# A change to a kernel

A Trainium2 kernel in raw Bass. Each change is traced through the code before it is run; then its result is given, and at the end why.

## The inputs

From the reference program:

~~~python
kernel_name = 'mk_vit_tower_cls_d2_tok_img1024_r4_108501'
~~~

The reference program's inputs, by name, type and shape:

~~~text
x: float32 [8, 1, 512, 256]
cls_tok: float32 [1, 1, 256]
L0_tok_w_qkv: float32 [768, 256]
L0_tok_b_qkv: float32 [768]
L0_tok_w_out: float32 [256, 256]
L0_tok_b_out: float32 [256]
L0_attn_W_alpha_w: float32 [256, 256]
L0_attn_W_alpha_b: float32 [256]
L0_attn_W_B_w: float32 [256, 256]
L0_attn_W_B_b: float32 [256]
L0_attn_W_C_w: float32 [256, 256]
L0_attn_W_C_b: float32 [256]
L0_attn_D_param: float32 [256]
L0_attn_ln_w: float32 [256]
L0_attn_ln_b: float32 [256]
L0_ffn_w1: float32 [1024, 256]
L0_ffn_conv_w: float32 [1024, 1, 3]
L0_ffn_conv_b: float32 [1024]
L0_ffn_w2: float32 [256, 1024]
L1_attn_W_in: float32 [1024, 256]
L1_attn_conv_w: float32 [512, 1, 4]
L1_attn_conv_b: float32 [512]
L1_attn_A_log: float32 [512, 16]
L1_attn_W_dt: float32 [512, 64]
L1_attn_b_dt: float32 [512]
L1_attn_W_B: float32 [16, 256]
L1_attn_W_C: float32 [16, 256]
L1_attn_W_out: float32 [256, 512]
L1_ffn_w_gate: float32 [1024, 256]
L1_ffn_w_up: float32 [1024, 256]
L1_ffn_w_down: float32 [256, 1024]
~~~

## The kernel

This version passes the check below. Parts that the changes do not touch are left out, as marked.

~~~python
from contextlib import ExitStack
import numpy as np
import concourse.bass as bass
from concourse import mybir
F32 = mybir.dt.float32
BF16 = mybir.dt.bfloat16
ALU = mybir.AluOpType
ACT = mybir.ActivationFunctionType
AX_X = mybir.AxisListType.X
RMAX = bass.bass_isa.ReduceOp.max
RADD = bass.bass_isa.ReduceOp.add
B, S, D = 8, 512, 256
T = S + 1
P = 128
KT = D // P
H, HD = 16, 16
HG = 4
NG = H // HG
QT = S // P
HID = 1024
HT = HID // P
DI, NS, DTR = 512, 16, 64
DT = DI // P
PAIR = 2
TURNS = B // PAIR
EPS = 1e-5
QMAX = 127.0
ROUND = 1.5 * 2.0 ** 23
SPLIT = T // 2 + 1
BANK = 512
ROWS_MAX = 6 * HD
KROWS = ROWS_MAX + 3
Q_PARTS = (0, 0, 1, 0, 1, 2)
K_PARTS = (0, 1, 0, 2, 1, 0)
VEC = {}
# ... lines 36 to 41 left out
NVEC = _n
SETUP_POOL = 6
SETUP_DVE = 5 + 5 + 2 + 15 + 1
Q_STEPS = (3, 3, 4, 5)
def plan_fills():
    order = []
    def each(*names):
        for p in range(PAIR):
            order.extend((n, p) for n in names)
    def ln(q):
        each(f"mean{q}")
        each(f"var{q}")
# ... lines 54 to 72 left out
FILLS = {}
for _i, _f in enumerate(plan_fills()):
    FILLS[_f] = (_i % 4, _i // 4)
NFILL = [sum(1 for s, _ in FILLS.values() if s == k) for k in range(4)]
NGRP = PAIR * NG
HEADS = PAIR * H
LAG_ST, LAG_PV = 6, 10
STEPS = HEADS + LAG_PV
O_STEP = LAG_PV + H + 2
def plan_units():
    u = []
    for s in range(STEPS):
        if s >= HG and s % HG == 0 and s <= HEADS:
            u.append(("M", s // HG - 1))
        if s < HEADS:
            u += [("S", s, t) for t in range(QT)]
        if s == O_STEP:
            u += [("O", 0, 0), ("O", 0, 1)]
    u += [("O", 1, 0), ("O", 1, 1)]
    return u
UNITS = {k: i for i, k in enumerate(plan_units())}
def build(nc, x, w, scratch, out):
    with ExitStack() as ctx:
        def sb(name, shape, dt=F32):
            return ctx.enter_context(nc.sbuf_tensor(name, shape, dt))
        sems = {}
        class Signal:
            def __init__(self, name, per):
                self.sem = ctx.enter_context(nc.semaphore(name))
                self.per, self.seen, self.name = per, 0, name
                sems[name] = self
            def by(self, ins, n=1):
                self.seen += n
                return ins.then_inc(self.sem, n)
            def wait(self, eng, k):
                assert 0 < k <= self.per, (self.name, k)
                eng.wait_ge(self.sem, k)
# ... lines 110 to 147 left out
        def big8(p, n):
            o = p * 2 * W8 + n * W8
            return big[:, o:o + W8].rearrange("p (c t) -> p c t", c=HT)
        def big_un(p):
            o = p * 2 * W8
            return big[:, o:o + KT * T].rearrange("p (c t) -> p c t", c=KT)
        def big_sq(p):
            o = p * 2 * W8 + KT * T
            return big[:, o:o + KT * T].rearrange("p (c t) -> p c t", c=KT)
        def big4(p, n):
            o = p * 2 * W8 + 2 * KT * T + n * DT * T
            return big[:, o:o + DT * T].rearrange("p (c t) -> p c t", c=DT)
        def mid2(p, n):
            o = p * 4 * DT * T + n * KT * T
            return mid[:, o:o + KT * T].rearrange("p (c t) -> p c t", c=KT)
        def mid1(p, n):
            o = p * 4 * DT * T + n * T
            return mid[:, o:o + T]
        def mid4(p, n):
            o = p * 4 * DT * T + n * DT * T
            return mid[:, o:o + DT * T].rearrange("p (c t) -> p c t", c=DT)
        def mid_bf(p, n, c):
            o = p * 4 * DT * T + n * KT * T
            return mid[:, o:o + c * T // 2 + c % 2].bitcast(BF16)[:, 0:c * T].rearrange("p (c t) -> p c t", c=c)
        W4 = DT * T
        def st(n, i):
            o = ((0, 2, 5)[n] + i % (2, 3, 2)[n]) * W4
            return big[:, o:o + W4].rearrange("p (c t) -> p c t", c=DT)
        def c_row(i):
            o = 7 * W4 + (i % 2) * T
            return big[:, o:o + T]
        psum = ctx.enter_context(nc.psum_tensor("psum", [P, 8 * BANK], F32))
        def slot(name, p, rows=P):
            s, _ = FILLS[name, p]
            o = s * 2 * BANK + BANK - SPLIT
            return psum[0:rows, o:o + T]
        def flat_slot(name, p):
            s, _ = FILLS[name, p]
            return psum[:, s * 2 * BANK:s * 2 * BANK + BANK]
        def unit(key):
            b = UNITS[key] % 3
            return psum[:, b * BANK:(b + 1) * BANK]
        def st_unit(v):
            o = (3 + 2 * (v % 2)) * BANK
            return psum[:, o:o + 2 * BANK].rearrange("p (k q) -> p k q", k=2)
        pv_bank = psum[:, 7 * BANK:8 * BANK]
        Y0 = 254
        y_psum = psum[:, Y0:Y0 + W4]
        Y_CUTS = [0] + [k * BANK - Y0 for k in range(1, 5)] + [W4]
        B0 = 6 * BANK - SPLIT
        b_psum = psum[:, B0:B0 + T]
        c_psum = psum[:, 7 * BANK:8 * BANK]
        turn_start = ctx.enter_context(nc.semaphore("turn_start"))
        pe_done, act_done, dve_done, pool_done = (
            ctx.enter_context(nc.semaphore(f"{n}_done")) for n in ("pe", "act", "dve", "pool"))
        weights_in = ctx.enter_context(nc.semaphore("weights_in"))
        raw_in = ctx.enter_context(nc.semaphore("raw_in"))
        setup_pool = ctx.enter_context(nc.semaphore("setup_pool"))
        setup_dve = ctx.enter_context(nc.semaphore("setup_dve"))
        setup_act = ctx.enter_context(nc.semaphore("setup_act"))
# ... lines 208 to 261 left out
        c_spread = Signal("c_spread", 2 * NS * PAIR)
        decay = Signal("decay", DT * NS * PAIR)
        c_copied = Signal("c_copied", 2 * NS * PAIR)
        b_used = Signal("b_used", NS * PAIR)
        scanned = Signal("scanned", NS * PAIR)
        hc_ready = Signal("hc_ready", NS * PAIR)
        y_summed = Signal("y_summed", NS * PAIR)
        gated = Signal("gated", PAIR)
        h3_ready = Signal("h3_ready", 2 * PAIR)
        g_deq = Signal("g_deq", HT * PAIR)
# ... lines 272 to 279 left out
        def col(name, k=0):
            return vec[:, VEC[name] + k:VEC[name] + k + 1]
        def chunks(name_ap):
            return ((0, SPLIT), (SPLIT, T))
        def q_of(q, p):
            return q * PAIR + p + 1
# ... lines 286 to 288 left out
        def q_step(q, p, n):
            return PAIR * sum(Q_STEPS[:q]) + p * Q_STEPS[q] + n
# ... lines 291 to 315 left out
        def wait_full(eng, name, p):
            s, n = FILLS[name, p]
            full[s].wait(eng, n + 1)
# ... lines 319 to 335 left out
                def store_parts(p):
                    qk_high.wait(sp, 4 * p + 4)
                    qk_rest.wait(sp, 3 * p + 3)
                    parts_stored[p].by(sp.dma_start(scratch[p].rearrange("c t p q -> p c t q"), parts), 16)
                def stack(p, t):
                    for dst, slots, t0 in ((q_stack, Q_PARTS, 0), (k_stack, K_PARTS, 2)):
                        for n, part in enumerate(slots):
                            stacked[p][t].by(sp.dma_start(
                                dst[HD * n:HD * n + HD, 8 * t:8 * t + 8, :],
                                scratch[p, part, t0 + t].rearrange("(h d) q -> d h q", d=HD)), 16)
                def stack_max(g):
                    unit_free.wait(sp, UNITS["M", g] + 1)
                    h0 = HG * (g % NG)
                    for c in range(3):
                        nm_stacked.by(sp.dma_start(q_stack[ROWS_MAX + c:ROWS_MAX + c + 1, h0:h0 + HG, :],
                                                   nm_rows[32 * c:32 * c + HG * QT, :]), 16)
# ... lines 352 to 372 left out
        def _(pe):
# ... lines 374 to 376 left out
            with pe.Fori(0, TURNS) as i:
                pe.wait_ge(turn_start, i + 1)
                pe.nop(nofuse=True)
                def slot_free(name, p):
                    s, n = FILLS[name, p]
                    if n:
                        sig, k = readers[in_slot[s, n - 1]]
                        sig.wait(pe, k)
                def fill(name, p, products, rows=P):
                    slot_free(name, p)
                    o = slot(name, p, rows)
                    for a, b in ((0, SPLIT), (SPLIT, T)):
                        for n, (lhs, rhs) in enumerate(products):
                            mm = nc.tensor.matmul(o[:, a:b], lhs, rhs[:, a:b], start=(n == 0),
                                                  stop=(n == len(products) - 1))
                    full[FILLS[name, p][0]].by(mm)
                def layer_norm(q, stream):
                    for p in range(PAIR):
                        if q == 1:
                            ln_normed.wait(pe, q_of(0, p))
                        elif q == 2:
                            h1_ready.wait(pe, 2 * p + 2)
                        elif q == 3:
                            h_ready.wait(pe, 2 * p + 2)
                        elif q == 4:
                            h3_ready.wait(pe, 2 * p + 2)
                        else:
                            cls_ready.wait(pe, p + 1)
                            unit_free.wait(pe, UNITS["O", p, 1] + 1)
                        fill(f"mean{q}", p, [(mean_w[:, :], stream(p)[:, k]) for k in range(KT)])
                    for p in range(PAIR):
                        ln_squared.wait(pe, q_of(q, p))
                        sq = big_sq(p) if q == 3 else mid2(p, 2)
                        fill(f"var{q}", p, [(mean_w[:, :], sq[:, k]) for k in range(KT)])
# ... lines 411 to 430 left out
                def unit_ready(key):
                    if UNITS[key] >= 3:
                        unit_free.wait(pe, UNITS[key] - 2)
                def scores(h):
                    if h % 8 == 0:
                        stacked[h // H][h % H // 8].wait(pe, 12 * 16)
                    for t in range(QT):
                        unit_ready(("S", h, t))
                        unit_full.by(nc.tensor.matmul(unit(("S", h, t)), q_stack[0:ROWS_MAX, h % H, t * P:(t + 1) * P],
                                                      k_stack[0:ROWS_MAX, h % H, :], start=True, stop=True))
                def shifted(h):
                    if h % HG == 0:
                        nm_stacked.wait(pe, 48 * (h // HG + 1))
                    for u in range(2):
                        v = 2 * h + u
                        if v >= 2:
                            probs_ready.wait(pe, v - 1)
                        for t in range(2):
                            k0 = (2 * u + t) * P
                            mm = nc.tensor.matmul(st_unit(v)[:, t], k_stack[0:KROWS, h % H, k0:k0 + P],
                                                  q_stack[0:KROWS, h % H, :], start=True, stop=True)
                        st_full.by(mm)
                def values(g, t):
                    if t == 0:
                        probs_ready.wait(pe, 2 * HG * (g + 1))
                        if g:
                            o_copied.wait(pe, g)
                    for j in range(HG):
                        mm = nc.tensor.matmul(pv_bank[32 * j:32 * j + 32, :], vaug[:, g // NG, t, HG * (g % NG) + j],
                                              probs[:, g % 2, j, t], start=(t == 0), stop=(t == QT - 1))
                    if t == QT - 1:
                        pv_done.by(mm)
                def project(p):
                    o_normed.wait(pe, NG * (p + 1))
                    for c in range(KT):
                        unit_ready(("O", p, c))
                        for g in range(NG):
                            mm = nc.tensor.matmul(unit(("O", p, c)), wo[:, g, c * P:(c + 1) * P], onorm[:, g],
                                                  start=(g == 0), stop=(g == NG - 1))
                        unit_full.by(mm)
                for s in range(STEPS):
                    if s >= HG and s % HG == 0 and s <= HEADS:
                        g = s // HG - 1
                        unit_ready(("M", g))
                        nm_done.wait(pe, 5 * (g + 1))
                        unit_full.by(nc.tensor.transpose(unit(("M", g))[0:96, 0:P // 2].bitcast(BF16), nm_parts[:, :],
                                                         identb[:, :]))
                    if s < HEADS:
                        scores(s)
                    if 0 <= s - LAG_ST < HEADS:
                        shifted(s - LAG_ST)
                    if s >= LAG_PV:
                        values((s - LAG_PV) // HG, (s - LAG_PV) % HG)
                    if s == O_STEP:
                        project(0)
                project(1)
                unit_free.wait(pe, len(UNITS))
                probs_ready.wait(pe, 2 * HG * NGRP)
                o_copied.wait(pe, NGRP)
                layer_norm(0, lambda p: hres[:, p])
                layer_norm(1, lambda p: mid2(p, 0))
                for p in range(PAIR):
                    affine.wait(pe, 2 * p + 2)
                    for name, wt in (("a", wa), ("u", wB)):
                        for c in range(KT):
                            fill(f"{name}{c}", p, [(wt[:, k, c * P:(c + 1) * P], mid2(p, 1)[:, k]) for k in range(KT)])
                for p in range(PAIR):
                    l0_scanned.wait(pe, p + 1)
                    for c in range(KT):
                        fill(f"c{c}", p, [(wC[:, k, c * P:(c + 1) * P], mid2(p, 5)[:, k]) for k in range(KT)])
                layer_norm(2, lambda p: hres[:, p])
                for p in range(PAIR):
                    q_ready.wait(pe, q_of(0, p))
                    for c in range(HT):
                        fill(f"f{c}", p, [(w1[:, k, c * P:(c + 1) * P], mid_bf(p, 1, 2)[:, k]) for k in range(KT)])
                for p in range(PAIR):
                    q_ready.wait(pe, q_of(1, p))
                    for c in range(KT):
                        fill(f"g{c}", p, [(w2[:, k, c * P:(c + 1) * P], mid_bf(p, 5, HT)[:, k]) for k in range(HT)])
                layer_norm(3, lambda p: hres[:, p])
                for p in range(PAIR):
                    ln_normed.wait(pe, q_of(3, p))
                    for c in range(DT):
                        fill(f"x{c}", p, [(wx[:, k, c * P:(c + 1) * P], big_un(p)[:, k]) for k in range(KT)])
                for p in range(PAIR):
                    for c in range(DT):
                        fill(f"z{c}", p, [(wz[:, k, c * P:(c + 1) * P], big_un(p)[:, k]) for k in range(KT)])
                for p in range(PAIR):
                    fill("bc", p, [(wbc[:, k], big_un(p)[:, k]) for k in range(KT)], rows=96)
                for p in range(PAIR):
                    for c in range(DT):
                        fill(f"d{c}", p, [(wdt[:, c * P:(c + 1) * P], big_un(p)[0:DTR, 0])])
                sp_pre.wait(pe, DT * PAIR)
                bc_split.wait(pe, 6 * PAIR)
                def spread_row(k, r, o0, a, b):
                    return nc.tensor.matmul(psum[:, o0:o0 + b - a], sel[:, r:r + 1].broadcast_to([96, P]),
                                            bcp[:, k // NS, a:b], start=True, stop=True)
                def spread_b(k):
                    if k:
                        b_used.wait(pe, k)
                    for a, b in ((0, SPLIT), (SPLIT, T)):
                        mm = spread_row(k, k % NS, B0 + a, a, b)
                    b_spread.by(mm)
                def spread_c(k, part):
                    if k or part:
                        c_copied.wait(pe, 2 * k + part)
                    a, b = ((0, SPLIT), (SPLIT, T))[part]
                    c_spread.by(spread_row(k, NS + k % NS, 7 * BANK, a, b))
                for k in range(2):
                    spread_b(k)
                    spread_c(k, 0)
                    spread_c(k, 1)
                for k in range(PAIR * NS):
                    n = k % NS
                    if k + 2 < PAIR * NS:
                        spread_b(k + 2)
                        spread_c(k + 2, 0)
                    hc_ready.wait(pe, k + 1)
                    if n == 0 and k:
                        gated.wait(pe, k // NS)
                    flat = st(2, n).rearrange("p c t -> p (c t)")
                    for m, (a, b) in enumerate(zip(Y_CUTS, Y_CUTS[1:])):
                        mm = nc.tensor.matmul(y_psum[:, a:b], ident[:, :], flat[:, a:b],
                                              start=(n == 0), stop=(n == NS - 1))
                        if m == 1 and k + 2 < PAIR * NS:
                            spread_c(k + 2, 1)
                    y_summed.by(mm)
                gated.wait(pe, PAIR)
                c_copied.wait(pe, 2 * NS * PAIR)
                b_used.wait(pe, NS * PAIR)
                for p in range(PAIR):
                    for c in range(KT):
                        fill(f"w{c}", p, [(wout[:, k, c * P:(c + 1) * P], mid4(p, 0)[:, k]) for k in range(DT)])
                layer_norm(4, lambda p: hres[:, p])
                for p in range(PAIR):
                    q_ready.wait(pe, q_of(2, p))
                    for c in range(HT):
                        for name, wt in (("G", wg), ("U", wu)):
                            fill(f"{name}{c}", p, [(wt[:, k, c * P:(c + 1) * P], mid_bf(p, 1, 2)[:, k]) for k in range(KT)])
                for p in range(PAIR):
                    q_ready.wait(pe, q_of(3, p))
                    for c in range(KT):
                        fill(f"y{c}", p, [(wd[:, k, c * P:(c + 1) * P], mid_bf(p, 5, HT)[:, k]) for k in range(HT)])
                for s in range(4):
                    full[s].wait(pe, NFILL[s])
                pe.drain().then_inc(pe_done, 1)
        @block.scalar
        def _(act):
            def run(o, a, func, **kw):
                return nc.scalar.activation(o, a, func, **kw)
            act.wait_ge(weights_in, 16 * n_plain)
            act.wait_ge(setup_dve, 1)
            run(aneg[:, :], vec[:, VEC["alog"]:VEC["alog"] + DT * NS], ACT.Exp).then_inc(setup_act, 1)
            act.wait_ge(setup_dve, SETUP_DVE)
            with act.Fori(0, TURNS) as i:
                act.wait_ge(turn_start, i + 1)
                act.nop(nofuse=True)
                def layer_norm(q):
                    for p in range(PAIR):
                        ln_centered.wait(act, q_of(q, p))
                        xc = big_un(p) if q == 3 else mid2(p, 1 if q == 1 else 0)
                        sq = big_sq(p) if q == 3 else mid2(p, 2)
                        ln_squared.by(run(sq, xc, ACT.Square))
                    for p in range(PAIR):
                        wait_full(act, f"var{q}", p)
                        ln_rstd.by(run(mid1(p, 14), slot(f"var{q}", p), ACT.Ln, bias=eps[:, 0:1]))
                    for p in range(PAIR):
                        ln_rstd.wait(act, 2 * PAIR * q + p + 1)
                        ln_rstd.by(run(mid1(p, 14), mid1(p, 14), ACT.Exp, scale=-0.5))
                for p in range(PAIR):
                    for c, name in enumerate(("q0", "q1", "k0", "k1")):
                        bias = col("bq" if c < 2 else "bk", c % 2)
                        wait_full(act, name, p)
                        qk_f32.by(run(qkf[:, p, c], flat_slot(name, p), ACT.Identity, bias=bias))
                        if c == 0 and p:
                            parts_stored[p - 1].wait(act, 16)
                        qk_high.by(run(parts[:, 0, c], flat_slot(name, p), ACT.Identity, bias=bias))
                qk_rest.wait(act, 3 * PAIR)
                full[FILLS["v1", PAIR - 1][0]].wait(act, FILLS["v1", PAIR - 1][1] + 1)
                for s in range(LAG_ST, STEPS + 2):
                    h = s - LAG_ST
                    if h < HEADS:
                        for u in range(2):
                            v = 2 * h + u
                            st_full.wait(act, v + 1)
                            if h >= 2 * HG and h % HG == 0 and u == 0:
                                pv_done.wait(act, h // HG - 1)
                            probs_ready.by(run(probs[:, h // HG % 2, h % HG, 2 * u:2 * u + 2], st_unit(v), ACT.Exp,
                                               scale=HD ** -0.5))
                    r, k = divmod(s - LAG_PV - HG, HG)
                    if r >= 0 and k == 0:
                        pv_done.wait(act, r + 1)
                        if r:
                            o_normed.wait(act, r)
                        o_copied.by(run(osb[:, :], pv_bank, ACT.Copy))
                    if r >= 0 and k == 1:
                        l_shuffled.wait(act, r + 1)
                        l_inverse.by(run(lsum[:, :], lsum[:, :], ACT.Ln))
                        l_inverse.wait(act, 2 * r + 1)
                        l_inverse.by(run(lsum[:, :], lsum[:, :], ACT.Exp, scale=-1.0))
                layer_norm(0)
                layer_norm(1)
                for p in range(PAIR):
                    ln_normed.wait(act, q_of(1, p))
                    for c in range(KT):
                        affine.by(run(mid2(p, 1)[:, c], mid2(p, 1)[:, c], ACT.Identity, bias=col("lnb", c),
                                      scale=col("lnw", c)))
                pads.wait(act, 4)
                for p in range(PAIR):
                    for c in range(KT):
                        wait_full(act, f"a{c}", p)
                        alpha_ready.by(run(mid2(p, 3)[:, c, 1:T], slot(f"a{c}", p)[:, 1:T], ACT.Sigmoid, bias=col("ba", c)))
                    for c in range(KT):
                        wait_full(act, f"u{c}", p)
                        u_ready.by(run(mid2(p, 4)[:, c], slot(f"u{c}", p), ACT.Identity, bias=col("bB", c)))
                layer_norm(2)
                for p in range(PAIR):
                    for c in range(HT + 2):
                        if c < HT:
                            f_deq.wait(act, HT * p + c + 1)
                            f_mid.by(run(big8(p, 1)[:, c], big8(p, 0)[:, c], ACT.Identity, bias=col("cb", c),
                                         scale=col("cw", 3 * c + 1)))
                        if c >= 2:
                            f_tap.wait(act, 2 * (HT * p + c - 2) + 2)
                            f_silu.by(run(big8(p, 1)[:, c - 2], big8(p, 1)[:, c - 2], ACT.Silu))
                layer_norm(3)
                for p in range(PAIR):
                    for c in range(DT):
                        wait_full(act, f"x{c}", p)
                        m_tap0.by(run(mid4(p, 0)[:, c], slot(f"x{c}", p), ACT.Identity, bias=col("mb", c),
                                      scale=col("mw", 4 * c + 3)))
                for p in range(PAIR):
                    for c in range(DT):
                        wait_full(act, f"z{c}", p)
                        z_silu.by(run(mid4(p, 1)[:, c], slot(f"z{c}", p), ACT.Silu))
                for p in range(PAIR):
                    for c in range(DT):
                        m_tap.wait(act, 3 * (DT * p + c) + 3)
                        m_silu.by(run(mid4(p, 0)[:, c], mid4(p, 0)[:, c], ACT.Silu))
                for p in range(PAIR):
                    for c in range(DT):
                        wait_full(act, f"d{c}", p)
                        sp_pre.by(run(mid4(p, 2)[:, c], slot(f"d{c}", p), ACT.Identity, bias=col("bdt", c)))
                for p in range(PAIR):
                    sp_pre.wait(act, DT * (p + 1))
                    sp_act.by(run(mid4(p, 3), mid4(p, 2), ACT.Abs))
                for p in range(PAIR):
                    sp_act.wait(act, p + 1)
                    sp_act.by(run(mid4(p, 3), mid4(p, 3), ACT.Exp, scale=-1.0))
                for p in range(PAIR):
                    sp_act.wait(act, PAIR + p + 1)
                    sp_act.by(run(big4(p, 0), mid4(p, 3), ACT.Ln, bias=1.0))
                dt_ready.wait(act, PAIR)
                bc_split.wait(act, 6 * PAIR)
                pads.wait(act, 6)
                for p in range(PAIR):
                    for n in range(NS):
                        k = NS * p + n
                        if k >= 2:
                            scanned.wait(act, k - 1)
                        for c in range(DT):
                            decay.by(run(st(0, n)[:, c, 1:T], mid4(p, 2)[:, c, 1:T], ACT.Exp,
                                         scale=aneg[:, c * NS + n:c * NS + n + 1]))
                        if k >= 2:
                            hc_ready.wait(act, k - 1)
                        for part, (a, b) in enumerate(((0, SPLIT), (SPLIT, T))):
                            c_spread.wait(act, 2 * k + part + 1)
                            c_copied.by(run(c_row(n)[:, a:b], c_psum[:, 0:b - a], ACT.Copy))
                layer_norm(4)
                for p in range(PAIR):
                    for c in range(HT):
                        g_deq.wait(act, HT * p + c + 1)
                        g_silu.by(run(big8(p, 0)[:, c], big8(p, 0)[:, c], ACT.Silu))
                g_silu.wait(act, HT * PAIR)
                act.drain().then_inc(act_done, 1)
        @block.vector
        def _(dve):
            V = nc.vector
            def affine2(o, a, s1, s2, op0, op1=ALU.bypass):
                return V.tensor_scalar(o, a, s1, s2, op0, op1)
            def over_channels(row, tiles=KT):
                return row.unsqueeze(1).broadcast_to([P, tiles, T])
            V.memset(eps[:, :], EPS).then_inc(setup_dve, 1)
            V.memset(mean_w[:, :], 1.0 / D).then_inc(setup_dve, 1)
            V.memset(nm_parts[:, :], 0.0).then_inc(setup_dve, 1)
            V.memset(wsum[:, :], 0.0).then_inc(setup_dve, 1)
            dve.wait_ge(setup_pool, 1)
            dve.wait_ge(setup_pool, SETUP_POOL)
            V.tensor_copy(identb[:, :], ident[:, :]).then_inc(setup_dve, 1)
            dve.wait_ge(raw_in, 16 * len(raw_w))
            raws = [big[:, n * raw_n:(n + 1) * raw_n] for n in range(len(raw_w))]
            done = 5
            dve.wait_ge(setup_dve, done)
            for n, raw in enumerate(raws):
                V.tensor_reduce(wsum[:, n:n + 1], raw, AX_X, ALU.add, apply_absolute_value=True).then_inc(setup_dve, 1)
                done += 1
            dve.wait_ge(setup_pool, SETUP_POOL + 1)
            affine2(wscale[:, :], wtot[:, :], 1.0 / (HID * D), 1e-5, ALU.mult, ALU.max).then_inc(setup_dve, 1)
            done += 1
            dve.wait_ge(setup_dve, done)
            V.reciprocal(winv[:, :], wscale[:, :]).then_inc(setup_dve, 1)
            done += 1
            dve.wait_ge(setup_dve, done)
            for n, raw in enumerate(raws):
                affine2(raw, raw, winv[:, n:n + 1], ROUND, ALU.mult, ALU.add).then_inc(setup_dve, 1)
            done += len(raws)
            dve.wait_ge(setup_dve, done)
            for raw in raws:
                affine2(raw, raw, ROUND, 1.0, ALU.subtract, ALU.min).then_inc(setup_dve, 1)
            done += len(raws)
            dve.wait_ge(setup_dve, done)
            for (t, _), raw in zip(raw_w, raws):
                affine2(t[:, :, :].rearrange("p k c -> p (k c)"), raw, -1.0, None, ALU.max).then_inc(setup_dve, 1)
            done += len(raws)
            dve.wait_ge(setup_act, 1)
            affine2(aneg[:, :], aneg[:, :], -1.0, None, ALU.mult).then_inc(setup_dve, 1)
            assert done + 1 == SETUP_DVE
            dve.wait_ge(weights_in, 16 * n_plain)
            dve.wait_ge(setup_dve, SETUP_DVE)
            with dve.Fori(0, TURNS) as i:
                dve.wait_ge(turn_start, i + 1)
                dve.nop(nofuse=True)
                def layer_norm(q, stream):
                    xc = [big_un(p) if q == 3 else mid2(p, 1 if q == 1 else 0) for p in range(PAIR)]
                    for p in range(PAIR):
                        wait_full(dve, f"mean{q}", p)
                        ln_centered.by(V.tensor_tensor(xc[p], stream(p), over_channels(slot(f"mean{q}", p)), ALU.subtract))
                    for p in range(PAIR):
                        ln_rstd.wait(dve, 2 * PAIR * q + PAIR + p + 1)
                        ln_normed.by(V.tensor_tensor(xc[p], xc[p], over_channels(mid1(p, 14)), ALU.mult))
                def absmax(q, p, a):
                    absmax_part.by(V.tensor_reduce(mid1(p, 6), a.rearrange("p c t -> p t c"), AX_X, ALU.max,
                                                   apply_absolute_value=True))
                def quantise(q, p, a, y, o, tiles):
                    absmax_all.wait(dve, q_of(q, p))
                    m, step, inv = mid1(p, 15), mid1(p, 7), mid1(p, 8)
                    n = 0
                    def next_step(ins):
                        nonlocal n
                        q_scale.by(ins)
                        n += 1
                        q_scale.wait(dve, q_step(q, p, n))
                    if q == 3:
                        next_step(V.tensor_tensor(m, m, mid1(p, 10), ALU.mult))
                    next_step(affine2(step, m, 1e-5, 1.0 / QMAX, ALU.max, ALU.mult))
                    next_step(V.reciprocal(inv, step))
                    if q == 3:
                        next_step(V.tensor_tensor(inv, inv, mid1(p, 10), ALU.mult))
                    if q == 2:
                        next_step(affine2(mid1(p, 9), step, wscale[:, 2:3], None, ALU.mult))
                        next_step(affine2(mid1(p, 10), step, wscale[:, 3:4], None, ALU.mult))
                    else:
                        k = {0: 0, 1: 1, 3: 4}[q]
                        next_step(affine2(mid1(p, 9), step, wscale[:, k:k + 1], None, ALU.mult))
                    assert n == Q_STEPS[q]
                    q_scaled.by(V.tensor_tensor(y, a, over_channels(inv, tiles), ALU.mult))
                    q_scaled.wait(dve, q_of(q, p))
                    q_ready.by(affine2(o, y, ROUND, ROUND, ALU.add, ALU.subtract))
                def add_ffn(f, name):
                    for p in range(PAIR):
                        for c in range(KT):
                            wait_full(dve, f"{name}{c}", p)
                            res_scaled.by(V.tensor_tensor(mid2(p, 2)[:, c], slot(f"{name}{c}", p), mid1(p, 9), ALU.mult))
                        for c in range(KT):
                            res_scaled.wait(dve, 2 * PAIR * f + 2 * p + c + 1)
                            h_ready.by(V.tensor_tensor(hres[:, p, c], hres[:, p, c], mid2(p, 2)[:, c], ALU.add))
# ... lines 797 to 812 left out
                def take_max(h):
                    for t in range(QT):
                        unit_full.wait(dve, UNITS["S", h, t] + 1)
                        k = h % HG * QT + t
                        if k == 0 and h:
                            nm_done.wait(dve, 5 * (h // HG))
                        unit_free.by(V.tensor_reduce(negmax[:, k:k + 1], unit(("S", h, t)), AX_X, ALU.max, negate=True))
# ... lines 820 to 834 left out
                for s in range(STEPS + 2):
                    if s >= HG and s % HG == 0 and s <= HEADS:
                        g = s // HG - 1
                        unit_full.wait(dve, UNITS["M", g] + 1)
# ... lines 839 to 845 left out
                    r, k = divmod(s - LAG_PV - HG, HG)
                    if r >= 0 and k == 0:
                        o_copied.wait(dve, r + 1)
                        l_shuffled.by(V.stream_shuffle(lsum[:, :], osb[:, :], mask=[16 + k % 16 for k in range(32)]))
# ... lines 850 to 856 left out
                for p in range(PAIR):
                    alpha_ready.wait(dve, 2 * p + 2)
                    u_ready.wait(dve, 2 * p + 2)
                    l0_scanned.by(V.tensor_tensor_scan(
                        mid2(p, 5).rearrange("p c t -> p (c t)"), mid2(p, 3).rearrange("p c t -> p (c t)"),
                        mid2(p, 4).rearrange("p c t -> p (c t)"), 0.0, ALU.mult, ALU.add))
                for p in range(PAIR):
                    for c in range(KT):
                        wait_full(dve, f"c{c}", p)
                        h1_part.by(V.scalar_tensor_tensor(out=hres[:, p, c], in0=slot(f"c{c}", p), scalar=col("bC", c),
                                                          in1=hres[:, p, c], op0=ALU.add, op1=ALU.add))
                    for c in range(KT):
                        h1_part.wait(dve, 2 * p + c + 1)
                        h1_ready.by(V.scalar_tensor_tensor(out=hres[:, p, c], in0=mid2(p, 0)[:, c], scalar=col("Dp", c),
                                                           in1=hres[:, p, c], op0=ALU.mult, op1=ALU.add))
                layer_norm(2, lambda p: hres[:, p])
                for p in range(PAIR):
                    ln_normed.wait(dve, q_of(2, p))
                    absmax(0, p, mid2(p, 0))
                for p in range(PAIR):
                    quantise(0, p, mid2(p, 0), mid2(p, 2), mid_bf(p, 1, 2), KT)
                for p in range(PAIR):
                    hd, acc = big8(p, 0), big8(p, 1)
                    def scale_back(c):
                        wait_full(dve, f"f{c}", p)
                        f_deq.by(V.tensor_tensor(hd[:, c], slot(f"f{c}", p), mid1(p, 9), ALU.mult))
                    scale_back(0)
                    scale_back(1)
                    for c in range(HT):
                        k = HT * p + c
                        f_mid.wait(dve, k + 1)
                        f_tap.by(V.scalar_tensor_tensor(out=acc[:, c, 1:T], in0=hd[:, c, 0:T - 1], scalar=col("cw", 3 * c),
                                                        in1=acc[:, c, 1:T], op0=ALU.mult, op1=ALU.add))
                        if c + 2 < HT:
                            scale_back(c + 2)
                        f_tap.wait(dve, 2 * k + 1)
                        f_tap.by(V.scalar_tensor_tensor(out=acc[:, c, 0:T - 1], in0=hd[:, c, 1:T], scalar=col("cw", 3 * c + 2),
                                                        in1=acc[:, c, 0:T - 1], op0=ALU.mult, op1=ALU.add))
                    if p:
                        f_silu.wait(dve, HT * p)
                        absmax(1, p - 1, big8(p - 1, 1))
                f_silu.wait(dve, HT * PAIR)
                absmax(1, PAIR - 1, big8(PAIR - 1, 1))
                for p in range(PAIR):
                    quantise(1, p, big8(p, 1), big8(p, 0), mid_bf(p, 5, HT), HT)
                add_ffn(0, "g")
                layer_norm(3, lambda p: hres[:, p])
                for p in range(PAIR):
                    for c in range(DT):
                        k = DT * p + c
                        m_tap0.wait(dve, k + 1)
                        xp, acc = slot(f"x{c}", p), mid4(p, 0)[:, c]
                        for n in range(1, 4):
                            if n > 1:
                                m_tap.wait(dve, 3 * k + n - 1)
                            m_tap.by(V.scalar_tensor_tensor(out=acc[:, n:T], in0=xp[:, 0:T - n], scalar=col("mw", 4 * c + 3 - n),
                                                            in1=acc[:, n:T], op0=ALU.mult, op1=ALU.add))
                for p in range(PAIR):
                    ps, dst = slot("bc", p, 96), bcp[:, p, 0:T]
                    r1, r2 = big_sq(p)[0:96, 0], big_sq(p)[0:96, 1]
                    wait_full(dve, "bc", p)
                    bc_split.by(V.tensor_copy(dst, ps))
                    bc_split.wait(dve, 6 * p + 1)
                    bc_split.by(V.tensor_tensor(r1, ps, dst, ALU.subtract))
                    bc_split.wait(dve, 6 * p + 2)
                    bc_split.by(V.tensor_copy(dst[32:64], r1[32:64]))
                    bc_split.by(V.tensor_copy(dst[64:96], r1[64:96]))
                    bc_split.wait(dve, 6 * p + 4)
                    bc_split.by(V.tensor_tensor(r2[64:96], r1[64:96], dst[64:96], ALU.subtract))
                    bc_split.wait(dve, 6 * p + 5)
                    bc_split.by(V.tensor_copy(dst[64:96], r2[64:96]))
                for p in range(PAIR):
                    e, u1 = mid4(p, 3), big4(p, 1)
                    sp_act.wait(dve, PAIR + p + 1)
                    sp_dve.by(affine2(u1, e, 1.0, 1.0, ALU.add, ALU.subtract))
                    sp_dve.wait(dve, 3 * p + 1)
                    sp_dve.by(V.tensor_tensor(u1, e, u1, ALU.subtract))
                    sp_act.wait(dve, 2 * PAIR + p + 1)
                    sp_dve.wait(dve, 3 * p + 2)
                    sp_dve.by(V.tensor_tensor(u1, big4(p, 0), u1, ALU.add))
                    sp_dve.wait(dve, 3 * p + 3)
                    dt_ready.by(V.scalar_tensor_tensor(out=mid4(p, 2).rearrange("p c t -> p (c t)"),
                                                       in0=mid4(p, 2).rearrange("p c t -> p (c t)"), scalar=0.0,
                                                       in1=u1.rearrange("p c t -> p (c t)"), op0=ALU.max, op1=ALU.add))
                dt_ready.wait(dve, PAIR)
                def spread(k):
                    b_spread.wait(dve, k + 1)
                    if k >= 3:
                        hc_ready.wait(dve, k - 2)
                    b_used.by(V.tensor_tensor(st(1, k), mid4(k // NS, 3), over_channels(b_psum, DT), ALU.mult))
                dtx_ready.wait(dve, PAIR)
                spread(0)
                for k in range(PAIR * NS):
                    if k + 1 < PAIR * NS:
                        spread(k + 1)
                    decay.wait(dve, DT * (k + 1))
                    b_used.wait(dve, k + 1)
                    flat = st(1, k).rearrange("p c t -> p (c t)")
                    scanned.by(V.tensor_tensor_scan(flat, st(0, k).rearrange("p c t -> p (c t)"), flat, 0.0,
                                                    ALU.mult, ALU.add))
                    if k and k % NS == 0 or k == PAIR * NS - 1:
                        p = (k - 1) // NS
                        y_summed.wait(dve, NS * (p + 1))
                        gated.by(V.tensor_tensor(mid4(p, 0), y_psum.rearrange("p (c t) -> p c t", c=DT), mid4(p, 1),
                                                 ALU.mult))
                for p in range(PAIR):
                    for c in range(KT):
                        wait_full(dve, f"w{c}", p)
                        h3_ready.by(V.tensor_tensor(hres[:, p, c], hres[:, p, c], slot(f"w{c}", p), ALU.add))
                layer_norm(4, lambda p: hres[:, p])
                for p in range(PAIR):
                    ln_normed.wait(dve, q_of(4, p))
                    absmax(2, p, mid2(p, 0))
                for p in range(PAIR):
                    quantise(2, p, mid2(p, 0), mid2(p, 2), mid_bf(p, 1, 2), KT)
                for p in range(PAIR):
                    for c in range(HT + 1):
                        if c < HT:
                            wait_full(dve, f"G{c}", p)
                            g_deq.by(V.tensor_tensor(big8(p, 0)[:, c], slot(f"G{c}", p), mid1(p, 9), ALU.mult))
                        if c:
                            wait_full(dve, f"U{c - 1}", p)
                            g_silu.wait(dve, HT * p + c)
                            prod.by(V.tensor_tensor(big8(p, 1)[:, c - 1], slot(f"U{c - 1}", p), big8(p, 0)[:, c - 1], ALU.mult))
                    prod.wait(dve, HT * (p + 1))
                    absmax(3, p, big8(p, 1))
                for p in range(PAIR):
                    quantise(3, p, big8(p, 1), big8(p, 0), mid_bf(p, 5, HT), HT)
                add_ffn(1, "y")
                h_ready.wait(dve, 4 * PAIR)
                dve.drain().then_inc(dve_done, 1)
        @block.gpsimd
        def _(pool):
            G = nc.gpsimd
            G.memset(ident[:, :], 0.0).then_inc(setup_pool, 1)
            G.memset(sel[:, :], 0.0).then_inc(setup_pool, 1)
            pool.wait_ge(setup_pool, 2)
            G.affine_select(out=ident[:, :], in_=ident[:, :], compare_op=ALU.not_equal, fill=1.0, base=0,
                            pattern=[[-1, P]], channel_multiplier=1).then_inc(setup_pool, 1)
            for c in range(3):
                pool.wait_ge(setup_pool, 3 + c)
                G.affine_select(out=sel[:, :], in_=sel[:, :], compare_op=ALU.not_equal, fill=1.0, base=-32 * c,
                                pattern=[[-1, 32]], channel_multiplier=1).then_inc(setup_pool, 1)
            pool.wait_ge(setup_dve, 10)
            G.partition_all_reduce(wtot[:, :], wsum[:, :], P, RADD).then_inc(setup_pool, 1)
            pool.wait_ge(setup_dve, SETUP_DVE)
            with pool.Fori(0, TURNS) as i:
                pool.wait_ge(turn_start, i + 1)
                pool.nop(nofuse=True)
                def reduce_absmax(q):
                    for p in range(PAIR):
                        absmax_part.wait(pool, q_of(q, p))
                        absmax_all.by(G.partition_all_reduce(mid1(p, 15), mid1(p, 6), P, RMAX))
                pads.by(G.memset(k_stack[ROWS_MAX:KROWS, :, :], 1.0))
                pads.wait(pool, 1)
                pads.by(G.memset(vaug[:, :, :, :, HD:32].rearrange("p b k h e -> p (b k h) e"), 1.0))
                for g in range(NGRP):
                    l_inverse.wait(pool, 2 * g + 2)
                    if g == NG:
                        unit_full.wait(pool, UNITS["O", 0, 1] + 1)
                    o_normed.by(G.tensor_tensor(onorm[:, g % NG], osb[:, :], lsum[:, :], ALU.mult))
                for p in range(PAIR):
                    if p == 0:
                        pv_done.wait(pool, NGRP)
                    pads.by(G.memset(mid2(p, 3)[:, :, 0:1], 0.0))
                reduce_absmax(0)
                reduce_absmax(1)
                for p in range(PAIR):
                    dt_ready.wait(pool, p + 1)
                    m_silu.wait(pool, DT * (p + 1))
                    dtx_ready.by(G.tensor_tensor(mid4(p, 3), mid4(p, 2), mid4(p, 0), ALU.mult))
                    if p == PAIR - 1:
                        for k in range(2):
                            pads.by(G.memset(st(0, k)[:, :, 0:1], 0.0))
                for p in range(PAIR):
                    for n in range(NS):
                        k = NS * p + n
                        scanned.wait(pool, k + 1)
                        c_copied.wait(pool, 2 * k + 2)
                        if k >= 2:
                            y_summed.wait(pool, k - 1)
                        hc_ready.by(G.tensor_tensor(st(2, k), st(1, k), c_row(k).unsqueeze(1).broadcast_to([P, DT, T]), ALU.mult))
                reduce_absmax(2)
                reduce_absmax(3)
                absmax_all.wait(pool, n_q)
                pool.drain().then_inc(pool_done, 1)
        for sig in sems.values():
            assert sig.seen == sig.per, (sig.name, sig.seen, sig.per)
_WEIGHTS = ["w1", "w2", "wg", "wu", "wd", "wq", "wk", "wv", "wo", "wa", "wB", "wC", "wx", "wz", "wbc", "wout", "wdt",
            "vec", "bv"]
def kernel(**inputs):
    import numpy as _np
# ... lines 1049 to 1084 left out
    x = nc.dram_tensor("in_x", (B, KT, P, S), F32, kind="ExternalInput").ap()
    w = {}
    for name in _WEIGHTS:
        arrays[f"in_{name}"] = _np.ascontiguousarray(ws[name])
        w[name] = nc.dram_tensor(f"in_{name}", ws[name].shape, F32, kind="ExternalInput").ap()
    scratch = nc.dram_tensor("scratch", (PAIR, 3, 4, P, S), BF16, kind="Internal").ap()
    out = nc.dram_tensor("out_0", (B, KT, P, T), F32, kind="ExternalOutput").ap()
# ... lines 1092 to 1096 left out
~~~

## The check

Each version is built for the chip and then run in the instruction-level simulator with its race detector on. The run must end, and the outputs must be finite and agree with the reference within bounds. A version can fail by a data race, a semaphore race, a deadlock, NaN or inf, wrong values, a read of memory that it has not written, or a refusal by the build. The simulator fills memory that was never written with NaN and refuses most reads of bytes that still belong to an earlier tile.

## Change 1, to the kernel above

~~~diff
--- before.py
+++ after.py
@@ -540,20 +540,23 @@
                     spread_b(k)
                     spread_c(k, 0)
                     spread_c(k, 1)
+                spread_b(2)
+                spread_b(3)
                 for k in range(PAIR * NS):
                     n = k % NS
                     if k + 2 < PAIR * NS:
-                        spread_b(k + 2)
                         spread_c(k + 2, 0)
                     hc_ready.wait(pe, k + 1)
                     if n == 0 and k:
                         gated.wait(pe, k // NS)
-                    flat = st(2, n).rearrange("p c t -> p (c t)")
+                    flat = st(2, k).rearrange("p c t -> p (c t)")
                     for m, (a, b) in enumerate(zip(Y_CUTS, Y_CUTS[1:])):
                         mm = nc.tensor.matmul(y_psum[:, a:b], ident[:, :], flat[:, a:b],
                                               start=(n == 0), stop=(n == NS - 1))
                         if m == 1 and k + 2 < PAIR * NS:
                             spread_c(k + 2, 1)
+                        if m == 2 and k + 4 < PAIR * NS:
+                            spread_b(k + 4)
                     y_summed.by(mm)
                 gated.wait(pe, PAIR)
                 c_copied.wait(pe, 2 * NS * PAIR)
@@ -689,13 +692,13 @@
                         if k >= 2:
                             scanned.wait(act, k - 1)
                         for c in range(DT):
-                            decay.by(run(st(0, n)[:, c, 1:T], mid4(p, 2)[:, c, 1:T], ACT.Exp,
+                            decay.by(run(st(0, k)[:, c, 1:T], mid4(p, 2)[:, c, 1:T], ACT.Exp,
                                          scale=aneg[:, c * NS + n:c * NS + n + 1]))
                         if k >= 2:
                             hc_ready.wait(act, k - 1)
                         for part, (a, b) in enumerate(((0, SPLIT), (SPLIT, T))):
                             c_spread.wait(act, 2 * k + part + 1)
-                            c_copied.by(run(c_row(n)[:, a:b], c_psum[:, 0:b - a], ACT.Copy))
+                            c_copied.by(run(c_row(k)[:, a:b], c_psum[:, 0:b - a], ACT.Copy))
                 layer_norm(4)
                 for p in range(PAIR):
                     for c in range(HT):
~~~

### Trace

1. The hunks in order.
- PE preamble: `spread_b(2)` and `spread_b(3)` are added before the k loop. They touch `b_psum`, `b_used` and `b_spread`.
- PE loop head: `spread_b(k + 2)` is removed, and its `b_used` wait goes with it.
- `flat = st(2, n)` becomes `st(2, k)`, an index into `big`.
- Inside the y matmuls, `spread_b(k + 4)` is added at m == 2, before `y_summed.by(mm)`.
- ACT: `st(0, n)` becomes `st(0, k)`, and `c_row(n)` becomes `c_row(k)`.

2. Index changes. `st` takes `i % (2, 3, 2)[n]`, so kinds 0 and 2 use modulo 2, and `c_row` uses `i % 2`. With k = 16p + n and 16 even, k % 2 equals n % 2; k = 17 and n = 1 both give slot 1. The addresses are identical, and the three renames change nothing.

3. Count of `b_spread`. The calls are now 0, 1, 2, 3, then k + 4 for k = 0..27, which is 4..31. That makes 32 increments, as before. Each index is issued once and in order.

4. Do the B rows collide with y in PSUM when a spread falls inside an accumulation group? `B0` = 3072 - 257 = 2815, so `b_psum` covers 2815..3327, banks 5 and 6. `y_psum` covers 254..2305, banks 0 to 4. C uses bank 7. The split at 257 makes each B matmul stay in one bank (257 columns in bank 5, 256 in bank 6). The zero region of a starting matmul is its own bank by the Trainium skill's PSUM page, so the open y group is untouched.

5. Can a B row be overwritten before DVE has read it? `spread_b(k)` keeps `b_used.wait(pe, k)`, and DVE's `spread(j)` raises `b_used` to j + 1 on completion. Row k is written only after spread(k-1) has read. This holds wherever the call stands.

6. Do the new waits end at the start?
- `spread_b(2)` needs `b_used` 2, from DVE spread(1) in DVE trip 0, which needs only `b_spread` 2.
- `spread_b(3)` needs 3, from spread(2) in DVE trip 1, after scan 0. Scan 0 needs `decay` 4, which ACT gives without further PE work; spread(2) needs `b_spread` 3.
- In PE trip 0, `hc_ready` 1 follows from scan 0 and `c_copied` 2. At m == 2, `spread_b(4)` needs `b_used` 4, from spread(3), which waits `hc_ready` 1 and `b_spread` 4.
All of these are met before `y_summed` 1.

7. General trip k. `spread_b(k+4)` needs DVE spread(k+3), in DVE trip k+2. That spread waits `hc_ready` k+1, which the PE has already passed, and `b_spread` k+4, issued in trip k-1. The preceding scan(k+1) needs `decay` 4(k+2), which comes from ACT trip k+1. ACT reaches it after the copies of C row k, spread at trip k-2. For k = 7, `b_used` 11 comes from spread(10), with `hc_ready` 8 already seen. An ordinary trip closes.

8. Does the `gated` step of DVE break that argument? The code is `if k and k % NS == 0 or k == PAIR * NS - 1:` followed by `y_summed.wait(dve, NS * (p + 1))`. At DVE trip 16, p = 15 // 16 = 0, so DVE waits for `y_summed` 16. This stands after spread(17) and scan 16, and before spread(18) of trip 17.

9. PE trips near there.
- k = 14: `spread_b(18)` needs `b_used` 18, from spread(17), at the head of DVE trip 16 and ahead of the gate. It is met.
- k = 15: at m == 2, 15 + 4 = 19 < 32, so `spread_b(19)` runs `b_used.wait(pe, 19)`. The nineteenth increment is spread(18), in DVE trip 17, behind the gate.
- The gate needs the sixteenth `y_summed`, which is `y_summed.by(mm)` at the end of PE trip 15, after m = 4.
So the PE, stopped at m == 2, cannot issue m = 3, m = 4 or the increment, while DVE cannot leave trip 16. No other engine increments `b_used` or `y_summed` in the printed lines.

10. Was this cycle present before? The old trip 15 called `spread_b(17)`, needing spread(16), in DVE trip 15, ahead of the gate. Old trip 16 called `spread_b(18)`, needing spread(17), also ahead of the gate. The lookahead of four, placed before `y_summed`, is what closes the loop.

11. Weighing. The left-out lines hold, among others, parts of `kernel`, `plan_fills` and the score phase; none can supply the missing increment, since `seen == per` already counts 32 for each signal. Renames, banks and counts are clean. The cycle at PE trip 15 and DVE trip 16 is met on every schedule in the first turn, so the expected failure is a deadlock.

Verdict before the run: it deadlocks (chance of passing: 2 in 100).

### Result

The version deadlocked.

~~~text
DeadlockException: Deadlock detected!
simulate(): machine quiescent with 26 timeline(s) still parked — deadlock:
  core 0 I-1566: parked on SemWait { wait: SyncWait { sync_type: semaphore, id: 174, ant_name: Some("b_used"), wait_mode: sem_ge_imm, wait_value: Some(19), wait_reg: None }, receive_overhead_ns: 29 }
  core 0 I-2689: parked on SemWait { wait: SyncWait { sync_type: semaphore, id: 171, ant_name: Some("c_spread"), wait_mode: sem_ge_imm, wait_value: Some(37), wait_reg: None }, receive_overhead_ns: 8 }
[cut]
~~~

## Trying a fix

Step 9 found it. The message's `b_used` wait for 19 is the PE's `spread_b(19)` in trip 15, held behind the step 8 gate. The `c_spread` wait for 37 is ACT's, for row 18, which PE trip 16 would issue. The rest is cut. Only this one call must follow `y_summed` 16.

~~~diff
--- before.py
+++ after.py
@@ -556,7 +556,9 @@
                         if m == 1 and k + 2 < PAIR * NS:
                             spread_c(k + 2, 1)
-                        if m == 2 and k + 4 < PAIR * NS:
+                        if m == 2 and n < NS - 1 and k + 4 < PAIR * NS:
                             spread_b(k + 4)
                     y_summed.by(mm)
+                    if n == NS - 1 and k + 4 < PAIR * NS:
+                        spread_b(k + 4)
                 gated.wait(pe, PAIR)
                 c_copied.wait(pe, 2 * NS * PAIR)
~~~

Trip 15 now raises `y_summed` to 16 before waiting for `b_used` 19, so DVE passes its gate and runs spread(18), whose `b_spread` 19 and `hc_ready` 16 are already supplied. Trip 31 issues no further B row, so the total stays 32, in order. Later trips keep the step 7 argument, and the last gate comes after every B read. The remaining risk is an unseen ordering race, which the unchanged `b_used` and `c_copied` waits make unlikely. Chance of passing: 93 in 100.

The patched version passed the check.

The run confirms that putting `spread_b(19)` behind `y_summed` 16 cures the deadlock, with no race found; it was not run on a chip. "Only this one call must follow" holds while DVE's gate stays in trip 16. Row 19 gives up its place before m = 3 and m = 4, while the lookahead of four and every other in-group call stay.

## Why change 1 failed

Two in-order engines deadlock when each waits for an increment that the other issues only after its own wait; the order of waits and increments in the PE and DVE loops decides this. Before the change, with a lookahead of two, every `b_used` wait that the PE met before `y_summed` 16 was for an increment that DVE issues ahead of the gate. A chip would hang too (not run): the Trainium skill's hang page names unsatisfiable semaphore waits as a cause.

The trace in hindsight. The forecast was right. Step 9 decided it, with step 8 placing the gate and step 10 showing why a lookahead of two was safe; these steps hold. Step 7's bound recounts: `spread(k+3)` waits `hc_ready` k+1 and `b_spread` k+4. Step 11's 32 is the count of `b_spread`, `b_used` and `y_summed`, not of each signal: `c_spread` counts 64 and `decay` 128. The first result settles the doubt over left-out lines in step 11, since the parked `b_used` value is exactly the predicted one. The patched version passed with step 7's order kept in the ordinary trips.

To carry over. When a producer's wait comes to stand ahead of one of its own increments, as with a longer lookahead inside an accumulation group, count which consumer trip must free each prefetched row, and check that the consumer does not reach it only after a wait for that increment. The group boundary is the place to recheck here.
